# A change to a kernel

A Trainium2 kernel in raw Bass. Each change is traced through the code before it is run; then its result is given, and at the end why.

## The inputs

From the reference program:

~~~python
kernel_name = 'mk_perceiver_d2_seqx_r8_99a78a'
~~~

The reference program's inputs, by name, type and shape:

~~~text
x: float32 [16, 64, 128]
ctx_768: float32 [16, 1601, 96]
L0_xattn_Wq: float32 [128, 128]
L0_xattn_Wk: float32 [128, 96]
L0_xattn_Wv: float32 [128, 96]
L0_xattn_Wo: float32 [128, 128]
L0_attn_miu_x: float32 [1, 1, 128]
L0_attn_lam: float32 [5, 1, 1, 128]
L0_attn_A: float32 [128, 160]
L0_attn_Bp: float32 [5, 32, 128]
L0_attn_td_miu: float32 [1, 1, 128]
L0_attn_tdA: float32 [128, 64]
L0_attn_tdB: float32 [64, 128]
L0_attn_u: float32 [2, 64]
L0_attn_Wk: float32 [128, 128]
L0_attn_Wv: float32 [128, 128]
L0_attn_Wr: float32 [128, 128]
L0_attn_Wo: float32 [128, 128]
L0_attn_Wg1: float32 [128, 160]
L0_attn_Wg2: float32 [160, 128]
L0_attn_gamma: float32 [128]
L0_attn_beta: float32 [128]
L0_ffn_gate_w: float32 [8, 128]
L0_ffn_expert_w: float32 [8, 128, 128]
L1_xattn_W_d2v: float32 [128, 96]
L1_xattn_b_d2v: float32 [128]
L1_xattn_W_img: float32 [128, 128]
L1_xattn_b_img: float32 [128]
L1_xattn_W_txt: float32 [128, 128]
L1_xattn_b_txt: float32 [128]
L1_xattn_W_att0: float32 [64, 128]
L1_xattn_b_att0: float32 [64]
L1_xattn_W_att1: float32 [64, 128]
L1_xattn_b_att1: float32 [64]
L1_xattn_W_f1: float32 [512, 256]
L1_xattn_b_f1: float32 [512]
L1_xattn_W_f2: float32 [128, 512]
L1_xattn_b_f2: float32 [128]
L1_attn_wq: float32 [128, 128]
L1_attn_wk: float32 [128, 128]
L1_attn_wv: float32 [128, 128]
L1_ffn_combine_weights: float32 [1024, 8]
L1_ffn_top_idx: int32 [256, 8]
L1_ffn_W1: float32 [8, 128, 512]
L1_ffn_b1: float32 [8, 512]
L1_ffn_W2: float32 [8, 512, 128]
L1_ffn_b2: float32 [8, 128]
~~~

## The kernel

This version passes the check below. Parts that the changes do not touch are left out, as marked.

~~~python
from contextlib import ExitStack
import concourse.bass as bass
from concourse import mybir
F32 = mybir.dt.float32
F16 = mybir.dt.float16
BF16 = mybir.dt.bfloat16
I8 = mybir.dt.int8
I32 = mybir.dt.int32
ALU = mybir.AluOpType
ACT = mybir.ActivationFunctionType
AX = mybir.AxisListType
RMAX = bass.bass_isa.ReduceOp.max
P = 128
B, T, C = 16, 64, 128
N = B * T
NT = N // P
# ... lines 17 to 19 left out
BANK = 512
# ... lines 21 to 26 left out
class Marks:
    def __init__(self, engine, sem):
        self.engine, self.sem, self.n = engine, sem, 0
    def done(self, ins):
        self.n += 1
        ins.then_inc(self.sem, 1)
        return self.n
    def settle(self):
        self.engine.wait_ge(self.sem, self.n)
    def step(self, ins):
        self.done(ins)
        self.settle()
class Shared:
    pass
def ln_vector(k, vec):
# ... lines 42 to 48 left out
    nc.vector.tensor_scalar(k.rstd[:, :], k.mv[:, :, 1], LN_EPS, None, ALU.add).then_inc(k.ln_var, 1)
    vec.wait_ge(k.ln_root, r + 1)
    k.v.step(nc.vector.reciprocal(k.rstd[:, :], k.rstd[:, :]))
    for t in range(NT):
        nc.vector.tensor_scalar(k.XN[:, t, :], k.X[:, t, :], k.mv[:, t, 0:1], k.rstd[:, t:t + 1],
                                ALU.subtract, ALU.mult).then_inc(k.ln_rows, 1)
def ln_scalar(k, act, ps):
# ... lines 56 to 58 left out
    for half in range(2):
        act.wait_ge(k.ln_turned, 2 * r + half + 1)
        nc.scalar.copy(k.XNT[:, half * BANK:(half + 1) * BANK], ps[:, half, :]).then_inc(k.ln_cols, 1)
def ln_tensor(k, pe, ps):
    nc, r = k.nc, k.ln_round
    for half in range(2):
        for t in range(4 * half, 4 * half + 4):
            pe.wait_ge(k.ln_rows, NT * r + t + 1)
            last = nc.tensor.transpose(ps[:, half, (t % 4) * P:(t % 4 + 1) * P], k.XN[:, t, :], k.ident[:, :])
        last.then_inc(k.ln_turned, 1)
def views(tensor, *parts):
# ... lines 70 to 77 left out
        if len(shape) == 3:
            ap = ap.rearrange("p (a b c) -> p a b c", a=shape[0], b=shape[1])
        out.append(ap)
        at += n
# ... lines 82 to 88 stand in the diff
    for name, i, _ in BITNETS:
# ... lines 90 to 99 stand in the diff
def quantise_weight(k, w, q, i):
    nc, v = k.nc, k.v
    rows, cols = w.shape
    low = k.PB[2][0:rows, 0:cols]
    v.step(nc.vector.tensor_scalar(low, w, k.thr[0:rows, 8 + i:9 + i], None, ALU.is_lt))
    v.step(nc.vector.scalar_tensor_tensor(q, w, k.thr[0:rows, i:i + 1], low, ALU.is_gt, ALU.subtract))
def xattn0_queries(k, ctx, d):
    nc = k.nc
    Qr = k.Qr
    with nc.Block() as block:
        @block.sync
        def _(sp):
            for dst, src in k.loads_first:
                sp.dma_start(dst, src).then_inc(k.s_first, 16)
            sp.dma_start(k.CT[0][:, :], d["ctxT"][:, 0:KV]).then_inc(k.ct_full, 16)
            sp.dma_start(k.raw, d["pack_raw"]).then_inc(k.s_raw, 16)
            for dst, src in k.loads_rest:
                sp.dma_start(dst, src).then_inc(k.s_rest, 16)
            sp.wait_ge(k.s_rest, 16 * len(k.loads_rest))
        @block.tensor
        def _(pe):
            pe.wait_ge(k.s_first, 16 * len(k.loads_first))
            ln_tensor(k, pe, k.PS[:, 0:2, :])
            for g in range(4):
                for half in range(2):
                    pe.wait_ge(k.ln_cols, 2 * k.ln_round + half + 1)
                    last = nc.tensor.matmul(k.PS[0:96, 2 * (g % 2) + 2 + half, :], k.WqT3[:, g, :],
                                            k.XNT[:, half * BANK:(half + 1) * BANK], start=True, stop=True)
# ... lines 128 to 138 stand in the diff
            ln_vector(k, vec)
# ... lines 140 to 156 stand in the diff
                clear_values(k, j)
            k.p.step(nc.gpsimd.memset(k.AM[:, :], 0.0))
def clear_values(k, j):
    k.p.step(k.nc.gpsimd.memset(k.VX[j][:, :, :, :], 0.0))
# ... lines 161 to 165 left out
OWN = {10: 1, 11: 1, 12: 2}
# ... lines 167 to 170 left out
def max_pieces(c):
    if c in OWN:
        first = sum(n for x, n in OWN.items() if x < c)
        return range(first, first + OWN[c]), True
    first, n = sum(OWN.values()), len(MX) - sum(OWN.values())
    return (range(first + n * c // MAXSLOTS, first + n * (c + 1) // MAXSLOTS) if c < MAXSLOTS else range(0)), False
def xattn0_attend(k, ctx, d):
    nc = k.nc
    KX, VX, CT, K1, K2, PB, QX, PS = k.KX, k.VX, k.CT, k.K1, k.K2, k.PB, k.QX, k.PS
    PO, PJ = PS[:, 6, 0:256], PS[:, 7, :]
    sem = lambda name: ctx.enter_context(nc.semaphore(name))
    ct_full, kx_full, m_full = k.ct_full, sem("kx_full"), sem("m_full")
    kx_ones, raw_used, v_clear = sem("kx_ones"), sem("raw_used"), sem("v_clear")
    sp_tick = sem("sp_tick")
    kp_full, vp_full, fin_full, mx_full, s_full, pv_done, mt_full = [
        sem(x) for x in ("kp_full", "vp_full", "fin_full", "mx_full", "s_full", "pv_done", "mt_full")]
    k1_done, v_done, exp_done = sem("k1_done"), sem("v_done"), sem("exp_done")
    k2_done, mx_red, nm_ready, mrow_ready, po_evac, fin_done, absd = [
        sem(x) for x in ("k2_done", "mx_red", "nm_ready", "mrow_ready", "po_evac", "fin_done", "absd")]
# ... lines 190 to 202 left out
    with nc.Block() as block:
        @block.sync
        def _(sp):
            def wait(sem, count):
                sp.wait_ge(sem, count)
                sp.sem_inc(sp_tick, 1)
            def step(s, j, full=False):
                pr, mx, mn, fn = parts(s, full)
                if full or s < B - 1:
                    if full or s >= 2:
                        wait(vp_full, 4 * (s - 1))
                        wait(absd, s - 1)
                    wait(ct_full, 16 * (s + 1))
                    sp.dma_start(CT[(j + 1) % 3][:, :], d["ctxT"][:, bass.ds((s + 1) * KV, KV)]).then_inc(ct_full, 16)
                if pr:
                    wait(k2_done, 4 * s + 4)
                    if full or s >= 3:
                        wait(s_full, 26 * (s - 2))
                    if full or s >= 1:
                        wait(kx_full, KXN * s)
                    for q, src in enumerate((K1, K2, K1)):
                        for g in range(4):
                            sp.dma_start(KX[j][32 * q:32 * q + 32, g, :],
                                         src[j][32 * g:32 * g + 32, :]).then_inc(kx_full, 16)
                if mx:
                    wait(mrow_ready, s)
                    if full or s >= 2:
                        wait(m_full, 16 * (s - 1))
                    sp.dma_start(QX[96:97, bass.ds(s - 1, 1), :, :].rearrange("o b g n -> o (b g n)"),
                                 k.mrow[:, :]).then_inc(m_full, 16)
# ... lines 233 to 235 left out
        def _(pe):
            def step(s, j, full=False):
# ... lines 238 to 256 left out
                for c in range(NC):
# ... lines 258 to 272 left out
                    if pr and c in KSLOT:
                        n = KSLOT[c]
                        if n == 0:
                            pe.wait_ge(ct_full, 16 * b0 + 16)
# ... lines 277 to 285 left out
                    if pr and c in VSLOT:
# ... lines 287 to 289 left out
                        else:
                            pe.wait_ge(v_done, 4 * b0 + n)
                        for cc in range(4 * n, min(4 * n + 4, NC)):
                            last = nc.tensor.matmul(PJ[0:rows_of(cc), (cc % 4) * P:(cc % 4 + 1) * P],
# ... lines 294 to 302 stand in the diff
                            p, hf = MX[i]
                            if full or bm > 0 or i >= 2:
                                pe.wait_ge(mx_red, 16 * bm + i - 1)
                            for n in (2 * hf, 2 * hf + 1):
                                o, w = KPIECES[n]
                                last = nc.tensor.matmul(PS[:, n, 0:w],
                                                        QX[0:96, bass.ds(bm, 1), p // 2, (p % 2) * P:(p % 2 + 1) * P]
# ... lines 310 to 334 left out
        def _(act):
            def step(s, j, full=False):
                pr, mx, mn, fn = parts(s, full)
                b0, b2 = s, s - 2
                j2 = (j + 1) % 3
                for c in range(NC):
                    if mn:
                        for half in range(2):
                            act.wait_ge(s_full, 26 * b2 + 2 * c + half + 1)
                            if half == 0 and (full or s > 2 or c >= 3):
                                act.wait_ge(pv_done, 13 * b2 + c - 2)
                            kv = rows_of(c)
                            nc.scalar.activation(PB[(j2 + c) % 3][0:kv, BANK * half:BANK * half + BANK],
                                                 PS[0:kv, 4 + half, :], ACT.Exp, scale=scale).then_inc(exp_done, 1)
                    if pr and c in KSLOT:
                        n = KSLOT[c]
                        o, w = KPIECES[n]
                        act.wait_ge(kp_full, 4 * b0 + n + 1)
                        if full or s >= 3:
                            act.wait_ge(kx_full, KXN * (b0 - 2))
                        nc.scalar.copy(K1[j][:, o:o + w], PJ[:, 0:w]).then_inc(k1_done, 1)
                    if pr and c in VSLOT:
                        n = VSLOT[c]
                        act.wait_ge(vp_full, 4 * b0 + n + 1)
                        if full or s >= 3:
                            act.wait_ge(pv_done, NC * (b0 - 2))
                        elif s == 2:
                            act.wait_ge(v_clear, 1)
                        m, kv = (4, P) if n < 3 else (1, rows_of(NC - 1))
                        src = PJ[0:kv, 0:m * P].rearrange("p (x e) -> p x e", e=32)
                        dst = VX[j][0:kv, 4 * n:4 * n + m, :, :].rearrange("p c g e -> p (c g) e")
                        nc.scalar.copy(dst[:, :, 0:24], src[:, :, 0:24])
                        nc.scalar.copy(dst[:, :, 32:40], src[:, :, 24:32]).then_inc(v_done, 1)
            steps(act, step)
        @block.vector
        def _(vec):
            def step(s, j, full=False):
                pr, mx, mn, fn = parts(s, full)
                b0, b1, b3 = s, s - 1, s - 3
                for c in range(NC):
# ... lines 375 to 379 left out
                    if pr and c in KSLOT:
# ... lines 381 to 383 left out
                        nc.vector.tensor_tensor(K2[j][:, o:o + w], PJ[:, 0:w], K1[j][:, o:o + w],
                                                ALU.subtract).then_inc(k2_done, 1)
                    pieces, own = max_pieces(c)
                    if pr if own else mx:
                        if c == min(OWN) and mx:
                            vec.wait_ge(nm_ready, b1 + 1)
                        for i in pieces:
                            p, hf = MX[i]
                            vec.wait_ge(mx_full, 16 * (b0 if own else b1) + i + 1)
                            if hf == 0:
                                src = PS[:, 0:2, :]
                                nc.vector.tensor_reduce(k.MP[:, p, 0:1], src, AX.XY, ALU.max).then_inc(mx_red, 1)
                            else:
# ... lines 397 to 402 stand in the diff
                            quantise_weight(k, *piece)
                        if c == NC - 1:
                            nc.vector.tensor_copy(k.WA[:, 7:8], k.WA[:, 6:7]).then_inc(raw_used, 1)
                    if c == MAXSLOTS - 1 and mx:
# ... lines 407 to 409 left out
                        nc.vector.tensor_reduce(k.NM[:, :], k.MP[:, :, :], AX.X, ALU.max,
                                                negate=True).then_inc(nm_ready, 1)
                    if c == FIN and fn:
                        vec.wait_ge(fin_full, b3 + 1)
                        nc.vector.reciprocal(k.rden[:, :], PJ[:, T:2 * T]).then_inc(k.r_ready, 1)
                        vec.wait_ge(k.r_ready, b3 + 1)
# ... lines 416 to 422 left out
                    if c == ABSSLOT and pr:
                        vec.wait_ge(ct_full, 16 * b0 + 16)
                        nc.vector.tensor_reduce(k.AM[0:KD, bass.ds(b0, 1)], CT[j][:, :], AX.X, ALU.max,
# ... lines 426 to 430 left out
        def _(pool):
            for j in range(2):
                k.p.step(nc.gpsimd.memset(KX[j][96:97, :, :], 1.0))
            nc.gpsimd.memset(KX[2][96:97, :, :], 1.0).then_inc(kx_ones, 1)
            pool.wait_ge(kx_ones, 1)
            pool.wait_ge(raw_used, 1)
# ... lines 437 to 459 stand in the diff
    wd, wi, wt, wa0, wa1, wf1, wf2, we0, we1 = views(
        k.raw, (KD, P), (P, P), (P, P), (P, 64), (P, 64), (P, 2 * FF), (P, FF), (P, P), (P, P))
    k.bw = {"d2v": wd, "img": wi, "txt": wt, "att0": wa0, "att1": wa1, "f1": wf1, "f2": wf2}
    k.ternary = [(wi, k.qimg[:, :], 1), (wt, k.qtxt[:, :], 2),
# ... lines 464 to 469 left out
def xattn0(k, d):
    nc = k.nc
    with ExitStack() as ctx:
        def sb(name, shape, dt=F32):
            return ctx.enter_context(nc.sbuf_tensor(name, shape, dt))
        k.QX = sb("QX", [97, B, 4, 256], F16)
        k.KX = [sb(f"KX{j}", [97, 4, KV], F16) for j in range(3)]
        k.VX = [sb(f"VX{j}", [P, NC, 4, 64]) for j in range(3)]
        k.CT = [sb(f"CT{j}", [KD, KV]) for j in range(3)]
        k.K1 = [sb(f"K1_{j}", [P, KV], F16) for j in range(3)]
        k.K2 = [sb(f"K2_{j}", [P, KV], F16) for j in range(3)]
        k.PB = [sb(f"PB{j}", [P, 1024]) for j in range(3)]
        k.WA = sb("WA", [P, 8])
        k.raw = k.VX[2][:, :, :, :].rearrange("p c g e -> p (c g e)")[:, 0:RAW]
        raw_weights(k)
        k.Qr = k.PB[0][0:96, :].bitcast(F16).rearrange("p (a n) -> p a n", a=2)
        k.R = sb("R", [P, 256])
        k.MP = sb("MP", [P, 8, 2])
        k.NM = sb("NM", [P, 8])
# ... lines 489 to 496 stand in the diff
        project_and_add(k, k.AT, k.Wo0T[:, :])
L = 8
NB = T // L
# ... lines 500 to 502 left out
def rwkv(k):
    nc, ps = k.nc, k.PS
    with ExitStack() as ctx:
        def sb(name, shape, dt=F32):
            return ctx.enter_context(nc.sbuf_tensor(name, shape, dt))
        def sem(name):
            return ctx.enter_context(nc.semaphore(name))
# ... lines 510 to 514 left out
        KK, V, R, G = sb("KK", [C, N]), sb("V", [C, N]), sb("RR", [C, N]), sb("GG", [C, N])
# ... lines 516 to 519 left out
        Y = sb("Y", [C, N])
        E, F, KS, RT, DB = sb("E", [C, N]), sb("F", [C, N]), sb("KS", [C, N]), sb("RT", [C, N]), sb("DB", [C, N // L])
        KT = [t[:, :].rearrange("p (b t) -> p b t", b=B) for t in (XX, IN[0], IN[1], IN[3], IN[4], BA)]
        KT.append(sb("KT7", [C, B, T])[:, :, :])
        gstats, gmv, grstd = sb("gstats", [P, 2 * NT, 6]), sb("gmv", [P, 2 * NT, 2]), sb("grstd", [P, 2 * NT])
# ... lines 525 to 534 stand in the diff
            return ap.rearrange("p a n -> p (a n)")
        def blocks(ap):
            return ap.rearrange("p (m e) -> p m e", e=L)
        def batches(ap):
            return ap.rearrange("p (b t) -> p b t", b=B)
        with nc.Block() as block:
            @block.tensor
            def _(pe):
                def product(pr, rows, lhsT, rhs, signal, start=True, stop=True):
                    for half in range(2):
                        last = nc.tensor.matmul(pair(pr)[0:rows, half, :], lhsT, rhs[:, half * BANK:(half + 1) * BANK],
# ... lines 546 to 548 left out
                def earlier_blocks(m):
                    pe.wait_ge(kt_ready, m)
                    if m == 1:
                        pe.wait_ge(zeroed, 1)
# ... lines 553 to 559 left out
                    if m == NB - 1:
                        last.then_inc(at_full, 1)
# ... lines 562 to 590 left out
                for half in range(2):
                    cols = slice(half * BANK, (half + 1) * BANK)
# ... lines 593 to 603 left out
                for lag in range(L):
# ... lines 605 to 610 left out
                    for half in range((n + BANK - 1) // BANK):
                        w = min(BANK, n - half * BANK)
                        last = nc.tensor.matmul(pair(1 + lag % 2)[:, half, 0:w], k.headsum[:, :],
                                                PR[lag % 2][:, half * BANK:half * BANK + w], start=True, stop=True)
# ... lines 615 to 619 left out
                pe.wait_ge(at_used, 1)
                for b in range(B):
                    for n in range(2):
                        h = slice(64 * n, 64 * n + 64)
                        col = b * T + L
                        last = nc.tensor.matmul(pair(0)[h, col // BANK, col % BANK:col % BANK + T - L],
                                                VT[h, b, :], AS[h, b, L:T], start=True, stop=True)
                last.then_inc(yi_full, 1)
                pe.wait_ge(y_ready, 1)
                for half in range(2):
                    for t in range(4 * half, 4 * half + 4):
                        last = nc.tensor.transpose(pair(1)[:, half, (t % 4) * P:(t % 4 + 1) * P],
# ... lines 632 to 642 stand in the diff
                for j in range(NMIX):
                    act.wait_ge(h_full, j + 1)
                    out = HA[:, :].rearrange("p (n j) -> p n j", j=NMIX)[:, :, j]
                    nc.scalar.activation(out, flat(pair((1, 2, 3, 0, 1)[j]))[0:MIX, :], ACT.Tanh).then_inc(h_tanh, 1)
                act.wait_ge(w1_full, 1)
                nc.scalar.activation(WH[:, :], flat(pair(3))[0:64, :], ACT.Tanh).then_inc(w_tanh, 1)
                act.wait_ge(w2_full, 1)
                nc.scalar.activation(W[:, :], flat(pair(1)), ACT.Identity, bias=k.td_miu[:, 0:1]).then_inc(w_ready, 1)
# ... lines 651 to 654 left out
                nc.scalar.copy(V[:, :], flat(pair(2))).then_inc(copies, 1)
                act.wait_ge(r_full, 1)
                nc.scalar.copy(R[:, :], flat(pair(3))).then_inc(copies, 1)
                act.wait_ge(g1_full, 1)
                nc.scalar.activation(GH2[:, :], flat(pair(1))[0:MIX, :], ACT.Tanh).then_inc(g_tanh, 1)
                act.wait_ge(g1_full, 2)
                nc.scalar.activation(GH[:, :], flat(pair(0)), ACT.Tanh).then_inc(g_tanh, 1)
                act.wait_ge(g2_full, 1)
                nc.scalar.copy(G[:, :], flat(pair(2))).then_inc(copies, 1)
                act.wait_ge(vt_full, 1)
                nc.scalar.copy(VT[:, :, :].rearrange("p b c -> p (b c)"), flat(pair(3))).then_inc(copies, 1)
                act.wait_ge(at_full, 1)
                nc.scalar.copy(AS[:, :, L:T], batches(flat(pair(3)))[:, :, L:T]).then_inc(at_used, 1)
                act.wait_ge(var_ready, 1)
                nc.scalar.activation(grstd[:, :], gmv[:, :, 1], ACT.Sqrt, bias=k.gn_eps[:, 0:1]).then_inc(var_root, 1)
            @block.gpsimd
            def _(pool):
# ... lines 672 to 687 left out
                for m in range(1, NB):
                    w = (m - 1) * L
                    own = nc.gpsimd.tensor_copy(KT[m - 1][:, :, w:m * L], ks[:, :, w:m * L])
                    if m == 1:
                        own.then_inc(kt_ready, 1)
# ... lines 693 to 698 left out
            def _(vec):
# ... lines 700 to 707 left out
                for s in range(NMIX):
# ... lines 709 to 711 left out
                    nc.vector.tensor_tensor(IN[s][:, :], TMP[:, :], k.XNT[:, :], ALU.add).then_inc(in_ready, 1)
# ... lines 713 to 717 left out
                nc.vector.tensor_tensor(KK[:, :], flat(pair(0)), EK[:, :], ALU.mult).then_inc(kk_ready, 1)
# ... lines 719 to 738 left out
                for lag in range(1, L):
                    w = L - lag
                    if lag == 2:
                        vec.wait_ge(copies, 4)
                        nc.vector.memset(flat(pair(3)), 0.0).then_inc(zeroed, 1)
# ... lines 744 to 752 left out
                vec.wait_ge(yi_full, 1)
                yt, yi = batches(Y[:, :])[:, :, L:T], batches(flat(pair(0)))[:, :, L:T]
                nc.vector.tensor_tensor(yt, yt, yi, ALU.add).then_inc(y_ready, 1)
                heads = [(t, n, pair(1)[:, t // 4, (t % 4) * P + 64 * n:(t % 4) * P + 64 * n + 64])
                         for t in range(NT) for n in range(2)]
                for t, n, y in heads:
                    if n == 0 and t % 4 == 0:
                        vec.wait_ge(yt_full, t // 4 + 1)
                    v.done(nc.vector.bn_stats(gstats[:, 2 * t + n, :], y))
                v.settle()
                for i in range(2 * NT - 1):
                    v.done(nc.vector.bn_aggr(gmv[:, i, :], gstats[:, i, :]))
# ... lines 765 to 779 stand in the diff
        def sb(name, shape, dt=F32):
            return ctx.enter_context(nc.sbuf_tensor(name, shape, dt))
        def sem(name):
            return ctx.enter_context(nc.semaphore(name))
        SC, EQ, OH = sb("SC", [P, NT, EX]), sb("EQ", [P, NT, EX]), sb("OH", [P, NT, EX])
        MXS = sb("MXS", [P, NT])
        gate_full, gate_read, ex_full, ex_used = [sem(x) for x in "gate_full gate_read ex_full ex_used".split()]
        def banks(t):
            return ps[:, 2 * (t % 4):2 * (t % 4) + 2, :]
        with nc.Block() as block:
# ... lines 790 to 861 left out
def vision(k, d):
    nc, ps, V, Q3 = k.nc, k.PS, k.V, k.Q3
    ct_full = k.vision_loads
# ... lines 865 to 867 left out
    for level in range(3):
        base = B * level
        with ExitStack() as ctx:
            def sb(name, shape, dt=F32):
                return ctx.enter_context(nc.sbuf_tensor(f"{name}_{level}", shape, dt))
# ... lines 873 to 881 left out
                        def step(b, j, turn, full):
                            if full or b >= 2:
                                sp.wait_ge(ct_full[j], 16 * turn)
                                sp.sem_inc(k.tick, 1)
                            sp.dma_start(V[0:KD, bass.ds(b, 1), 0:KV].rearrange("p b n -> p (b n)"),
                                         d["ctxT"][:, bass.ds(b * KV, KV)]).then_inc(ct_full[j], 16)
# ... lines 888 to 911 left out
                    def step(b, j, turn, full):
                        quantise(b, j, turn, full)
                        if level < 2 and (full or b >= 2):
                            largest(b - 2)
                        if level == 2:
                            vec.wait_ge(qi_ready, base + b + 1)
                            nc.vector.tensor_copy(Q3[:, bass.ds(b, 1), cut:KV].rearrange("p b n -> p (b n)"),
                                                  QI[j][:, cut:KV]).then_inc(qc_ready, 1)
# ... lines 920 to 927 left out
                    def step(b, j, turn, full):
                        pool.wait_ge(qi_ready, base + b + 1)
                        pool.sem_inc(k.pool_tick, 1)
                        if level < 2:
                            if full or b >= 2:
                                pool.wait_ge(layer_full, base + b - 1)
                                pool.sem_inc(k.pool_tick, 1)
                            nc.gpsimd.tensor_copy(QB[j][0:rows, 0:cut], QI[j][0:rows, 0:cut]).then_inc(qb_ready, 1)
                        else:
                            nc.gpsimd.tensor_copy(Q3[:, bass.ds(b, 1), 0:cut].rearrange("p b n -> p (b n)"),
                                                  QI[j][:, 0:cut]).then_inc(qb_ready, 1)
# ... lines 939 to 941 left out
                    def step(b, j, turn, full):
                        pe.wait_ge(qb_ready, base + b + 1)
                        pe.wait_ge(qc_ready, base + b + 1)
                        if full or b >= 2:
                            pe.wait_ge(v_ready, base + b - 1)
                        if level < 2:
                            for n, (o, w) in enumerate(KPIECES):
                                last = nc.tensor.matmul(four(j)[:, n, 0:w], weights[:, :], QB[j][0:rows, o:o + w],
                                                        start=True, stop=True)
                        else:
                            turned = four(j).rearrange("p a n -> p (a n)").bitcast(BF16)
                            for c in range(NC):
                                last = nc.tensor.transpose(
                                    turned[0:rows_of(c), c * P:(c + 1) * P],
                                    Q3[:, bass.ds(b, 1), c * P:c * P + rows_of(c)].rearrange("p b n -> p (b n)"),
                                    k.ident16[:, :])
                        last.then_inc(layer_full, 1)
# ... lines 959 to 982 left out
                    def step(b, j, turn, full):
                        if level == 2:
                            collect(b, j)
                            return
                        cast(b, j, turn, full)
                        if full or b >= 1:
                            collect(b - 1, 1 - j)
# ... lines 990 to 998 left out
    nc, ps = k.nc, k.PS
# ... lines 1000 to 1030 left out
def image_attention(k, d, a):
    nc, ps = k.nc, k.PS
    with ExitStack() as ctx:
        def sb(name, shape, dt=F32):
            return ctx.enter_context(nc.sbuf_tensor(f"{name}_{a}", shape, dt))
        def sem(name):
            return ctx.enter_context(nc.semaphore(f"{name}_{a}"))
# ... lines 1038 to 1051 left out
        with nc.Block() as block:
# ... lines 1053 to 1127 left out
            def _(vec):
# ... lines 1129 to 1134 left out
                for half in range(2):
                    cols = slice(half * BANK, (half + 1) * BANK)
# ... lines 1137 to 1166 left out
def quantised_ffn(k):
    nc, ps = k.nc, k.PS
    with ExitStack() as ctx:
        def sb(name, shape, dt=F32):
            return ctx.enter_context(nc.sbuf_tensor(name, shape, dt))
        def sem(name):
            return ctx.enter_context(nc.semaphore(name))
# ... lines 1174 to 1181 left out
        with nc.Block() as block:
            @block.tensor
            def _(pe):
                pe.wait_ge(in_ready, 1)
                for m in range(4):
                    for half in range(2):
                        cols = slice(half * BANK, (half + 1) * BANK)
# ... lines 1189 to 1212 left out
            def _(vec):
# ... lines 1214 to 1236 left out
                xs = k.X[:, :, :].rearrange("p t c -> p (t c)")
                v.step(nc.vector.scalar_tensor_tensor(xs, ps[:, 0:2, :].rearrange("p a n -> p (a n)"),
                                                      k.osc[:, 5:6], xs, ALU.mult, ALU.add))
def xattn1(k, d):
    nc = k.nc
    with ExitStack() as ctx:
        def sb(name, shape, dt=F32):
            return ctx.enter_context(nc.sbuf_tensor(name, shape, dt))
        k.FU = sb("FU", [P, N])
        k.TQ = sb("TQ", [P, N], BF16)
        k.T8 = sb("T8", [P, N], I8)
        k.amx, k.amx4 = sb("amx", [P, 2]), sb("amx4", [P, 4])
        k.AM2 = sb("AM2", [P, 2 * B])
        k.avg = sb("avg", [P, B])
        k.txt = [ctx.enter_context(nc.semaphore(x)) for x in ("txt_in", "txt_full", "txt_amax", "txt_ready")]
        k.vision_loads = [ctx.enter_context(nc.semaphore(x)) for x in ("ctq_even", "ctq_odd")]
        k.vision_sems = [ctx.enter_context(nc.semaphore(x)) for x in (
            "qi_ready qb_ready qc_ready layer_full v_ready amax_done scaled").split()]
        with ExitStack() as large:
            k.V = large.enter_context(nc.sbuf_tensor("VS", [P, B, SLOT], F32))
            k.Q3 = large.enter_context(nc.sbuf_tensor("Q3", [P, B, KV], BF16))
            vision(k, d)
            text_queries(k)
            image_attention(k, d, 0)
            image_attention(k, d, 1)
        quantised_ffn(k)
def xattn_self(k):
    nc, ps = k.nc, k.PS
    with ExitStack() as ctx:
        def sb(name, shape, dt=F32):
            return ctx.enter_context(nc.sbuf_tensor(name, shape, dt))
        def sem(name):
            return ctx.enter_context(nc.semaphore(name))
        QT, KTT, VV = sb("QTs", [C, N]), sb("KTs", [C, N]), sb("VVs", [T, B, C])
        S, A = sb("Ss", [P, PAIRS, T]), sb("As", [P, PAIRS, T])
        AT = sb("ATs", [T, PAIRS, P])
        mx, den = sb("mxs", [P, PAIRS]), sb("dens", [P, PAIRS])
        qk_full, qk_copied, v_full, s_full, s_ready, e_done, a_ready, t_full, t_copied, o_full = [sem(x) for x in (
            "qk_full qk_copied vs_full ss_full ss_ready es_done as_ready ts_full ts_copied os_full").split()]
        with nc.Block() as block:
# ... lines 1277 to 1327 left out
            def _(vec):
# ... lines 1329 to 1343 left out
                xs = k.X[:, :, :].rearrange("p t c -> p (t c)")
                v.step(nc.vector.tensor_tensor(xs, xs, ps[:, 6:8, :].rearrange("p a n -> p (a n)"), ALU.add))
        k.ln_round += 1
def expert_loads(k, ctx, d):
    def sb(name, shape):
        return ctx.enter_context(k.nc.sbuf_tensor(name, shape, F32))
# ... lines 1350 to 1353 left out
def moe(k):
    nc, ps, W1, W2, CW = k.nc, k.PS, k.W1, k.W2, k.CW
    with ExitStack() as ctx:
        def sb(name, shape, dt=F32):
            return ctx.enter_context(nc.sbuf_tensor(name, shape, dt))
        def sem(name):
            return ctx.enter_context(nc.semaphore(name))
# ... lines 1361 to 1370 left out
        with nc.Block() as block:
            @block.tensor
            def _(pe):
# ... lines 1374 to 1376 left out
                def hidden(e, pieces=range(MT)):
                    pe.wait_ge(w_split, 2 * e + 1)
                    for m in pieces:
# ... lines 1380 to 1382 left out
                        cols = slice(m * P, (m + 1) * P)
# ... lines 1384 to 1389 left out
                def output(e, tiles=range(NT)):
# ... lines 1391 to 1395 left out
                    for t in tiles:
                        cols = slice(t * P, (t + 1) * P)
# ... lines 1398 to 1424 left out
            def _(act):
# ... lines 1426 to 1439 left out
                nc.scalar.copy(CWT[:, :], ps[0:EX, 0:2, :].rearrange("p a n -> p (a n)")).then_inc(cwt_ready, 1)
            @block.gpsimd
            def _(pool):
                pool.wait_ge(k.experts_in, loaded)
                for e in range(EX):
                    for w, wh, wl in ((W1[:, e, :], W1H[:, e, :], W1L[:, e, :]),
                                      (W2[:, e, :, :], W2H[:, e, :, :], W2L[:, e, :, :])):
                        k.p.step(nc.gpsimd.tensor_copy(wh, w))
                        nc.gpsimd.tensor_tensor(wl, w, wh, ALU.subtract).then_inc(w_split, 1)
            @block.vector
            def _(vec):
# ... lines 1451 to 1455 left out
                nc.vector.tensor_tensor(XL[:, :], k.XNT[:, :], XH[:, :], ALU.subtract).then_inc(x_split, 1)
# ... lines 1457 to 1459 left out
                def low_halves(e):
                    for m in range(MT):
# ... lines 1462 to 1464 left out
                        nc.vector.tensor_tensor(HL[e % 2][:, m, :], HG[e % 2][:, m, :], HH[e % 2][:, m, :],
                                                ALU.subtract).then_inc(hl_ready, 1)
                low_halves(0)
                for e in range(EX):
                    if e + 1 < EX:
                        low_halves(e + 1)
                    else:
                        vec.wait_ge(bias_full, 1)
                        vec.wait_ge(y_used, NT * e)
                        xs = k.X[:, :, :].rearrange("p t c -> p (t c)")
                        v.step(nc.vector.tensor_tensor(xs, xs, ps[:, 2:4, :].rearrange("p a n -> p (a n)"), ALU.add))
                    if e >= 1:
                        vec.wait_ge(y_used, NT * e)
                    for t in range(NT):
                        if t % 4 == 0:
                            vec.wait_ge(y_full, 2 * e + t // 4 + 1)
                        nc.vector.scalar_tensor_tensor(
                            k.X[:, t, :], ps[:, 4 + 2 * (e % 2) + t // 4, (t % 4) * C:(t % 4 + 1) * C],
                            CW[:, t, e:e + 1], k.X[:, t, :], ALU.mult, ALU.add).then_inc(y_used, 1)
                vec.wait_ge(y_used, NT * EX)
        k.ln_round += 1
def store_stage(k, out):
    nc = k.nc
    with nc.Block() as block:
        @block.sync
        def _(sp):
# ... lines 1491 to 1497 stand in the diff
    with ExitStack() as ctx:
        def sb(name, shape, dt=F32):
            return ctx.enter_context(nc.sbuf_tensor(name, shape, dt))
        def sem(name):
            return ctx.enter_context(nc.semaphore(name))
        k.PS = ctx.enter_context(nc.psum_tensor("PS", [P, 8, BANK], F32))
        k.X = sb("X", [P, NT, C])
        k.XN = sb("XN", [P, NT, C])
# ... lines 1506 to 1515 left out
        k.wsc, k.thr = sb("wsc", [P, 8]), sb("thr", [P, 16])
        pack_all = sb("pack_all", [P, 5 * P + 8 + 9 + T + NT])
        k.ident, k.ones, k.inv_count, k.bcols, k.WqT2, k.WkT2, k.WvT2, k.causal, k.tokid = views(
            pack_all, (P, P), (P, P), (P, 8), (P, 9), (P, C), (P, C), (P, C), (P, T), (P, NT))
# ... lines 1520 to 1528 left out
        k.WqT3, k.hmask, k.WkT, k.WvT = views(pack_first, (C, 4, 96), (96, 4), (KD, P), (KD, P))
        early_parts = [(P, C), (P, 2, 4, P), (C, NMIX * MIX), (MIX, NMIX, C), (C, 64), (64, C), (C, C), (C, C), (C, C),
                       (C, C), (C, 160), (P, C), (MIX, C), (P, P), (C, 10), (P, 1), (C, EX), (C, EX, C), (P, EX)]
        pack_early = early.enter_context(nc.sbuf_tensor("pack_early", [P, d["pack_early"].shape[1]], F32))
        (k.Wo0T, k.pick, k.mixA, k.mixB, k.tdA, k.tdB, k.WkT1, k.WvT1, k.WrT1, k.Wo1T, k.Wg1, k.Wg2a, k.Wg2b,
         k.headsum, k.cols, k.gn_eps, k.gateT, k.EWT, k.rank) = views(pack_early, *early_parts)
        k.miu_x, k.td_miu, k.u, k.gamma, k.beta = [k.cols[:, i:i + 1] for i in range(5)]
        k.lam = k.cols[:, 5:10]
        k.g_local, k.g_all, k.tick, k.pool_tick = sem("g_local"), sem("g_all"), sem("tick"), sem("pool_tick")
        k.g_rounds_v = k.g_rounds_p = 0
        k.ln_var, k.ln_root, k.ln_rows, k.ln_turned, k.ln_cols = [
            sem(x) for x in ("ln_var", "ln_root", "ln_rows", "ln_turned", "ln_cols")]
        k.s_first, k.s_raw, k.s_rest, k.s_out, k.o_full, k.lists_in, k.experts_in = [
            sem(x) for x in ("s_first", "s_raw", "s_rest", "s_out", "o_full", "lists_in", "experts_in")]
        k.v = Marks(nc.vector, sem("vector_steps"))
        k.a = Marks(nc.scalar, sem("scalar_steps"))
        k.p = Marks(nc.gpsimd, sem("pool_steps"))
        k.loads_first = [(k.X[:, :, :], d["x"].rearrange("b q c -> (b q) c").rearrange("(t p) c -> p t c", p=P)),
# ... lines 1547 to 1566 stand in the diff
        flat = [v.reshape(v.shape[0], -1) for v in arrays]
        return np.concatenate([np.pad(v, ((0, P - v.shape[0]), (0, 0))) for v in flat], axis=1)
    d = {"x": a["x"]}
    d["ctxT"] = a["ctx_768"].transpose(2, 0, 1).reshape(KD, B * KV)
    wq = np.broadcast_to(a["L0_xattn_Wq"].T.reshape(C, 4, 1, 32), (C, 4, 3, 32))
# ... lines 1572 to 1599 left out
    inv_count = np.broadcast_to((1.0 / count).astype(np.float32), (P, 8))
# ... lines 1601 to 1627 left out
~~~

## The check

Each version is built for the chip and then run in the instruction-level simulator with its race detector on. The run must end, and the outputs must be finite and agree with the reference within bounds. A version can fail by a data race, a semaphore race, a deadlock, NaN or inf, wrong values, a read of memory that it has not written, or a refusal by the build. The simulator fills memory that was never written with NaN and refuses most reads of bytes that still belong to an earlier tile. The race detector takes semaphore waits and drains, with what follows from them, as order. Queue order serves between TensorE's matmuls and transposes, except in the row-tile case below; on another engine it does not order a compute instruction's write after an earlier compute instruction's read, whatever the distance. It also counts as data races, when nothing orders them, two engines on one PSUM bank and 32-partition quadrant, reads included; two matmuls from different row tiles of one tiling mode into one bank and quadrant; and two Pool instructions in which different Q7 cores both read or both write the same 16 partitions, the cores being counted from each operand's start partition. A wait on an engine's compute instruction covers its earlier compute instructions. Most reads of SBUF or PSUM bytes last written under another tensor's name are refused, padding included.

## Change 1, to the kernel above

~~~diff
--- before.py
+++ after.py
@@ -82,7 +82,7 @@
     return out
 BITNETS = [("d2v", 0, KD * P), ("img", 1, P * P), ("txt", 2, P * P), ("att0", 3, 64 * P), ("att1", 4, 64 * P),
            ("f1", 5, 512 * 256), ("f2", 6, 512 * P)]
-def weight_scales(k, vec):
+def weight_sums(k, vec):
     nc, v = k.nc, k.v
     v.step(nc.vector.memset(k.WA[:, :], 0.0))
     vec.wait_ge(k.s_raw, 16)
@@ -90,10 +90,12 @@
         w = k.bw[name]
         v.done(nc.vector.tensor_reduce(k.WA[0:w.shape[0], i:i + 1], w, AX.X, ALU.add, apply_absolute_value=True))
     v.settle()
-    vec.wait_ge(k.s_rest, 16 * len(k.loads_rest))
     nc.vector.tensor_copy(k.WA[:, 7:8], k.WA[:, 6:7]).then_inc(k.w_sums, 1)
+def weight_scales(k, vec):
+    nc, v = k.nc, k.v
     vec.wait_ge(k.w_total, 1)
-    v.step(nc.vector.tensor_tensor(k.wsc[:, :], k.PS[:, 0, 0:8], k.inv_count[:, :], ALU.mult))
+    nc.vector.tensor_tensor(k.wsc[:, :], k.PS[:, 0, 0:8], k.inv_count[:, :], ALU.mult).then_inc(k.w_sums, 1)
+    vec.wait_ge(k.w_sums, 2)
     v.step(nc.vector.tensor_scalar(k.wsc[:, :], k.wsc[:, :], 1e-5, None, ALU.max))
     v.done(nc.vector.tensor_scalar(k.thr[:, 0:8], k.wsc[:, :], 0.5, None, ALU.mult))
     v.step(nc.vector.tensor_scalar(k.thr[:, 8:16], k.wsc[:, :], -0.5, None, ALU.mult))
@@ -128,11 +130,15 @@
                 last.then_inc(k.q_full, 1)
                 if g >= 1:
                     pe.wait_ge(k.q_split, g)
-            pe.wait_ge(k.w_sums, 1)
-            nc.tensor.matmul(k.PS[:, 0, 0:8], k.ones[:, :], k.WA[:, :], start=True, stop=True).then_inc(k.w_total, 1)
         @block.scalar
         def _(act):
             ln_scalar(k, act, k.PS[:, 0:2, :])
+            for g in range(4):
+                act.wait_ge(k.q_full, g + 1)
+                if g >= 2:
+                    act.wait_ge(k.q_masked, 4 * (g - 1))
+                nc.scalar.copy(Qr[:, g % 2, :].rearrange("p (a n) -> p a n", a=2),
+                               k.PS[0:96, 2 * (g % 2) + 2:2 * (g % 2) + 4, :]).then_inc(k.q_high, 1)
         @block.vector
         def _(vec):
             vec.wait_ge(k.s_first, 16 * len(k.loads_first))
@@ -140,17 +146,15 @@
             for g in range(4):
                 ps = k.PS[0:96, 2 * (g % 2) + 2:2 * (g % 2) + 4, :]
                 qr = Qr[:, g % 2, :].rearrange("p (a n) -> p a n", a=2)
-                vec.wait_ge(k.q_full, g + 1)
-                k.v.step(nc.vector.tensor_copy(qr[:, :, :], ps))
+                vec.wait_ge(k.q_high, g + 1)
                 nc.vector.tensor_tensor(qr[64:96, :, :], ps[64:96, :, :], qr[64:96, :, :],
                                         ALU.subtract).then_inc(k.q_split, 1)
                 vec.wait_ge(k.q_split, g + 1)
                 for h in range(4):
-                    k.v.done(nc.vector.tensor_scalar(k.QX[0:96, :, g, h * T:(h + 1) * T],
-                                                     Qr[:, g % 2, :].rearrange("p (b q) -> p b q", b=B),
-                                                     k.hmask[:, h:h + 1], None, ALU.mult))
-            k.v.settle()
-            weight_scales(k, vec)
+                    nc.vector.tensor_scalar(k.QX[0:96, :, g, h * T:(h + 1) * T],
+                                            Qr[:, g % 2, :].rearrange("p (b q) -> p b q", b=B),
+                                            k.hmask[:, h:h + 1], None, ALU.mult).then_inc(k.q_masked, 1)
+            vec.wait_ge(k.q_masked, 16)
         @block.gpsimd
         def _(pool):
             for j in range(2):
@@ -294,9 +298,15 @@
                                                     CT[j][:, cc * P:cc * P + rows_of(cc)], k.WvT[:, :],
                                                     start=True, stop=True)
                         last.then_inc(vp_full, 1)
+                    if not full and s == 0 and c == 6:
+                        pe.wait_ge(k.w_sums, 1)
+                        nc.tensor.matmul(PS[:, 0, 0:8], k.ones[:, :], k.WA[:, :], start=True,
+                                         stop=True).then_inc(k.w_total, 1)
                     pieces, own = max_pieces(c)
                     if pr if own else mx:
                         bm, jm = (b0, j) if own else (b1, j1)
+                        if not full and s == 0 and c == min(OWN):
+                            pe.wait_ge(k.w_sums, 2)
                         if c in (0, min(OWN)):
                             pe.wait_ge(kx_full, KXN * bm + KXN)
                         for i in pieces:
@@ -397,6 +407,10 @@
                                 w = KV - 2 * BANK
                                 src = PS[:, 2:4, :].rearrange("p a n -> p (a n)")[:, 0:w]
                                 nc.vector.tensor_reduce(k.MP[:, p, 1:2], src, AX.X, ALU.max).then_inc(mx_red, 1)
+                    if not full and s == 0 and c == 5:
+                        weight_sums(k, vec)
+                    if not full and s == 0 and c == 6:
+                        weight_scales(k, vec)
                     if not full and s == 0 and c >= 7:
                         for piece in k.ternary[(c - 7) * len(k.ternary) // (NC - 7):
                                                (c - 6) * len(k.ternary) // (NC - 7)]:
@@ -437,23 +451,26 @@
             clear_values(k, 2)
             nc.gpsimd.memset(k.gmax[:, :], 0.0).then_inc(v_clear, 1)
             pool.wait_ge(v_clear, 1)
+def project_tiles(k, lhsT, wT, half):
+    for t in range(4 * half, 4 * half + 4):
+        last = k.nc.tensor.matmul(k.PS[:, half, (t % 4) * P:(t % 4 + 1) * P], lhsT[:, t * P:(t + 1) * P], wT,
+                                  start=True, stop=True)
+    last.then_inc(k.o_full, 1)
+def add_tiles(k, vec):
+    for half in range(2):
+        vec.wait_ge(k.o_full, 2 * k.add_round + half + 1)
+        xs = k.X[:, 4 * half:4 * half + 4, :].rearrange("p t c -> p (t c)")
+        k.v.done(k.nc.vector.tensor_tensor(xs, xs, k.PS[:, half, :], ALU.add))
+    k.v.settle()
 def project_and_add(k, lhsT, wT):
-    nc, r = k.nc, k.add_round
-    with nc.Block() as block:
+    with k.nc.Block() as block:
         @block.tensor
         def _(pe):
-            for t in range(NT):
-                last = nc.tensor.matmul(k.PS[:, t // 4, (t % 4) * P:(t % 4 + 1) * P], lhsT[:, t * P:(t + 1) * P],
-                                        wT, start=True, stop=True)
-                if t % 4 == 3:
-                    last.then_inc(k.o_full, 1)
+            for half in range(2):
+                project_tiles(k, lhsT, wT, half)
         @block.vector
         def _(vec):
-            for half in range(2):
-                vec.wait_ge(k.o_full, 2 * r + half + 1)
-                xs = k.X[:, 4 * half:4 * half + 4, :].rearrange("p t c -> p (t c)")
-                k.v.done(nc.vector.tensor_tensor(xs, xs, k.PS[:, half, :], ALU.add))
-            k.v.settle()
+            add_tiles(k, vec)
     k.add_round += 1
 RAW = 18 * P
 def raw_weights(k):
@@ -489,8 +506,9 @@
         k.mrow = sb("mrow", [8, P], F16)
         k.rden = sb("rden", [P, T])
         k.AT = k.XNT
-        k.q_full, k.q_split, k.r_ready, k.ct_full, k.w_sums, k.w_total = [ctx.enter_context(nc.semaphore(name)) for name in (
-            "q_full", "q_split", "r_ready", "ct_full", "w_sums", "w_total")]
+        k.q_full, k.q_high, k.q_split, k.q_masked, k.r_ready, k.ct_full, k.w_sums, k.w_total = [
+            ctx.enter_context(nc.semaphore(name)) for name in (
+                "q_full", "q_high", "q_split", "q_masked", "r_ready", "ct_full", "w_sums", "w_total")]
         xattn0_queries(k, ctx, d)
         k.ln_round += 1
         xattn0_attend(k, ctx, d)
@@ -525,10 +543,10 @@
         AS = sb("AS", [P, B, T])
         (xx_ready, h_full, h_tanh, miu_full, in_ready, w1_full, w_tanh, k_full, w2_full, w_ready, wm_ready, exps,
          kk_ready, v_full, r_full, copies, g1_full, g_tanh, g2_full, vt_full, pr_ready, lag_full, lag_used, kt_ready,
-         at_full, at_used, yi_full, y_ready, yt_full, yn_ready, yc_full, var_ready, var_root, zeroed) = [sem(x) for x in (
+         at_full, at_used, yi_full, y_ready, yt_full, yn_ready, yc_full, var_ready, var_root, zeroed, gated) = [sem(x) for x in (
              "xx_ready h_full h_tanh miu_full in_ready w1_full w_tanh k_full w2_full w_ready wm_ready exps kk_ready "
              "v_full r_full copies g1_full g_tanh g2_full vt_full pr_ready lag_full lag_used kt_ready at_full "
-             "at_used yi_full y_ready yt_full yn_ready yc_full var_ready var_root zeroed").split()]
+             "at_used yi_full y_ready yt_full yn_ready yc_full var_ready var_root zeroed gated").split()]
         def pair(i):
             return ps[:, 2 * i:2 * i + 2, :]
         def flat(ap):
@@ -632,11 +650,14 @@
                                                    Y[:, t * P:(t + 1) * P], k.ident[:, :])
                     last.then_inc(yt_full, 1)
                 for half in range(2):
+                    pe.wait_ge(yn_ready, half + 1)
                     for t in range(4 * half, 4 * half + 4):
-                        pe.wait_ge(yn_ready, 2 * t + 2)
                         last = nc.tensor.transpose(pair(2)[:, half, (t % 4) * P:(t % 4 + 1) * P], k.XN[:, t, :],
                                                    k.ident[:, :])
                     last.then_inc(yc_full, 1)
+                for half in range(2):
+                    pe.wait_ge(gated, half + 1)
+                    project_tiles(k, Y, k.Wo1T, half)
             @block.scalar
             def _(act):
                 ln_scalar(k, act, ps[:, 0:2, :])
@@ -765,15 +786,22 @@
                 nc.vector.bn_aggr(gmv[:, 2 * NT - 1, :], gstats[:, 2 * NT - 1, :]).then_inc(var_ready, 1)
                 vec.wait_ge(var_root, 1)
                 v.step(nc.vector.reciprocal(grstd[:, :], grstd[:, :]))
-                for t, n, y in heads:
-                    i = 2 * t + n
-                    nc.vector.tensor_scalar(k.XN[:, t, 64 * n:64 * n + 64], y, gmv[:, i, 0:1], grstd[:, i:i + 1],
-                                            ALU.subtract, ALU.mult).then_inc(yn_ready, 1)
-                vec.wait_ge(yc_full, 2)
-                v.step(nc.vector.tensor_scalar(Y[:, :], flat(pair(2)), k.gamma[:, 0:1], k.beta[:, 0:1], ALU.mult, ALU.add))
-                v.step(nc.vector.tensor_tensor(Y[:, :], Y[:, :], G[:, :], ALU.mult))
+                for half in range(2):
+                    own = slice(NT * half, NT * half + NT)
+                    x = k.XN[:, 4 * half:4 * half + 4, :].rearrange("p t (n c) -> p (t n) c", n=2)
+                    y = pair(1)[:, half, :].rearrange("p (h c) -> p h c", c=64)
+                    v.step(nc.vector.tensor_tensor(x, y, gmv[:, own, 0:1].broadcast_to([P, NT, 64]), ALU.subtract))
+                    nc.vector.tensor_tensor(x, x, grstd[:, own].unsqueeze(2).broadcast_to([P, NT, 64]),
+                                            ALU.mult).then_inc(yn_ready, 1)
+                for half in range(2):
+                    cols = slice(half * BANK, (half + 1) * BANK)
+                    vec.wait_ge(yc_full, half + 1)
+                    v.step(nc.vector.tensor_scalar(Y[:, cols], pair(2)[:, half, :], k.gamma[:, 0:1], k.beta[:, 0:1],
+                                                   ALU.mult, ALU.add))
+                    nc.vector.tensor_tensor(Y[:, cols], Y[:, cols], G[:, cols], ALU.mult).then_inc(gated, 1)
+                add_tiles(k, vec)
         k.ln_round += 1
-        project_and_add(k, Y, k.Wo1T[:, :])
+        k.add_round += 1
 def expert_ffn(k):
     nc, ps = k.nc, k.PS
     with ExitStack() as ctx:
@@ -1491,7 +1519,6 @@
             sp.dma_start(out.rearrange("b q c -> (b q) c").rearrange("(t p) c -> p t c", p=P),
                          k.X[:, :, :]).then_inc(k.s_out, 16)
             sp.wait_ge(k.s_out, 16)
-STAGES = "123456"
 def perceiver_kernel(nc, d, out):
     k = Shared()
     k.nc, k.ln_round, k.add_round = nc, 0, 0
@@ -1547,20 +1574,14 @@
                          (pack_all[:, :], d["pack_all"]), (pack_first[:, :], d["pack_first"])]
         k.loads_rest = [(pack_early[:, :], d["pack_early"]), (k.ident16[:, :], d["c_ident16"]),
                         (k.b_f2[:, :], d["b_f2"].broadcast_to([P, C]))]
-        if "1" in STAGES:
-            xattn0(k, d)
-        if "2" in STAGES:
-            rwkv(k)
-        if "3" in STAGES:
-            expert_ffn(k)
+        xattn0(k, d)
+        rwkv(k)
+        expert_ffn(k)
         early.close()
-        if "4" in STAGES:
-            xattn1(k, d)
+        xattn1(k, d)
         expert_loads(k, ctx, d)
-        if "5" in STAGES:
-            xattn_self(k)
-        if "6" in STAGES:
-            moe(k)
+        xattn_self(k)
+        moe(k)
         store_stage(k, out)
 def layouts(np, a):
     def pack(*arrays):
~~~

### Trace

1. Hunks in order.
 - `weight_scales` is split. `weight_sums` writes `WA` and raises `w_sums` to 1. `weight_scales` reads bank 0, writes `wsc` and `thr`, and raises `w_sums` to 2. The `s_rest` wait goes.
 - Query block: the ones matmul leaves PE. The copy of PSUM banks 2-5 into `Qr` moves from Vector to Scalar. New semaphores are `q_high` and `q_masked`.
 - Attend, PE: the ones matmul into `PS[:, 0, 0:8]` stands at s=0, c=6, with a wait for `w_sums` 2 at c=10.
 - Attend, Vector: sums at c=5, scales at c=6.
 - `project_and_add` is split into `project_tiles` and `add_tiles`.
 - rwkv: `gated` is added, `yn_ready` counts 2 instead of 16, normalisation goes by half, and the projection (banks 0, 1) joins the block.
 - `STAGES` is removed.

2. Query block, Scalar's turn. g=0: Scalar waits `q_full` 1, reads banks 2-3 and writes `Qr[:,0]`, 96 by 2 by 512 on both sides. g=1: banks 4-5 into `Qr[:,1]`. g=2: it first waits `q_masked` 4*(2-1)=4, which is all four masks of g=0; g=3 waits 8, those of g=1. Those masks are the last readers of the slot, and the Vector subtract into `qr[64:96]` precedes them through `q_split`. Overwriting `Qr` early is excluded by `act.wait_ge(k.q_masked, 4 * (g - 1))`.

3. Could PE overwrite a bank that Scalar is still reading? Before group g+1 PE passes `pe.wait_ge(k.q_split, g)`, so Vector's subtract of group g-1 is complete. Vector issued that subtract after `vec.wait_ge(k.q_high, g + 1)` for its own group, so Scalar's read is covered too. Group g+1 reuses exactly the banks of g-1.
 Could Scalar and Vector meet in one bank? For one g, Vector reads only after `q_high`. Scalar's next group is in the other pair, and its group after that needs `q_full`, which hangs on `q_split`. The Trainium skill's page on PSUM counts read against read as a collision; here no such pair is left unordered. ScalarE may read PSUM and write fp16 to SBUF.

4. End of the query block: 4 groups of 4 masks make 16, matching `vec.wait_ge(k.q_masked, 16)`. PE's removed wait for `w_sums` went with its matmul, and Vector's `w_total` wait moved with `weight_scales`, so neither is orphaned.

5. The dropped `s_rest` wait: what did it guard? `inv_count` and `ones` are views of `pack_all`, which is in `loads_first`; both PE and Vector waited `s_first`. For the later weights SP itself ends with `sp.wait_ge(k.s_rest, 16 * len(k.loads_rest))`. `raw` is still guarded by `vec.wait_ge(k.s_raw, 16)`, in front of every reduce.

6. Does anything touch `raw`, which lies in `VX[2]`, before c=5? Scalar writes `VX[2]` at s=2 behind `v_clear` 1, and Pool clears it behind `raw_used`, raised at c=NC-1 of s=0. The printed Pool loop in the query block runs over two buffers, but its header is left out. `quantise_weight` starts at c=7, after scales at c=6, and uses `PB[2]`, which the Exp step reaches only once mn holds. Good.

7. Is there a cycle at s=0? Vector at c=5 waits only for `s_raw` and its own steps, after its K slots up to 5, which need PE's work up to c=5. PE at c=6 runs its V piece, then waits `w_sums` 1 and issues the matmul. Vector at c=6 waits `w_total`. PE at c=10 waits `w_sums` 2, given by Vector at c=6. Every wait points backwards. The left-out PE lines hold the remaining slot waits.

8. Bank 0 at s=0: the maxima write banks 0-3. With mx false at s=0 the first is c=10 (`OWN`). PE passes `pe.wait_ge(k.w_sums, 2)` there, so Vector's read of `PS[:, 0, 0:8]` is finished. Apart from the ones matmul, earlier c at s=0 use bank 7 (PJ). LN's use of banks 0-1 ended with the previous block.
 `WA`: column 7 is written again at c=NC-1; Vector has waited `w_total`, so PE's read is over. `wsc` is written, `w_sums` 2 awaited, then changed in place. `w_sums` 1 cannot be confused with 2, since the second increment needs `w_total`, hence PE's wait.

9. rwkv normalisation, half 0: `own` = 0:8, t = 0..3, x = [P, 8, 64] with (t n) index 2t+n, matching the index of `gmv`. Half 1: `own` = 8:16, t = 4..7. y is bank 2 or 3, 512 = 8*64. The subtract takes one PSUM input and one SBUF input; the multiply has two SBUF inputs on the same partitions. `v.step` orders the pair. Both `yt_full` counts were awaited by the statistics loop. Same arithmetic, so values stand. `broadcast_to` and `unsqueeze` on SBUF views are builder calls; `broadcast_to` stands in `b_f2`, while `unsqueeze` is not printed elsewhere.

10. PE waits `yn_ready` 1, then 2, and two increments exist. It transposes into banks 4, then 5. Vector at `yc_full` 1 reads bank 4 while PE may write bank 5: distinct. Vector writes `Y[:, cols]`; PE's earlier transposes of all of `Y` ended before `yt_full` 2. `G` is covered by `copies` 4, already awaited.

11. The merged projection: PE waits `gated` 1, reads `Y[:, 0:512]` and writes bank 0 while Vector may write columns 512 onward and read bank 5. Bank 0's last reader was the Vector add that raised `y_ready`, awaited by PE before the Y transposes. Half 1 waits `gated` 2. `add_tiles`: `add_round` is 1 after stage one, so the waits are 3 and 4 on `o_full`, which stood at 2. Vector reads bank 0 after 3, while PE writes bank 1. `k.add_round += 1` follows the block. The X write comes after LN's reads, chained through `ln_rows`, PE, and later Vector waits. `k.Wo1T` is a [C, C] view and serves as an operand unsliced.

12. `STAGES`: all printed uses are removed together. Space does not change; three semaphores are added.

13. Weighing: no fault appears in the printed lines. The riskiest new access is the ones matmul into bank 0 in the middle of attend, closed by `pe.wait_ge(k.w_sums, 2)` before the first maxima. The merged projection into bank 0 comes next, closed by `y_ready` and `gated`. What remains is the unseen slot waits and the `unsqueeze` call. The forecast is a pass.

Verdict before the run: it passes the check (chance of passing: 89 in 100).

### Result

The version passed the check.

## Why change 1 passed

A near version failed with a data race:

~~~text
PsumBankConflict: PSUM bank conflict (core 0): PE WRITE(PS) and the earlier DVE READ(PS) both use PSUM bank 0, partitions 0-31, and nothing orders them: the earlier instruction is DVE instruction #60 and engine PE is only synchronized with DVE instructions through #59.
Prior Instruction I-3979 : DVE TensorTensor wait:S[w_total]>=1 out=[dt.float32@wsc_set:[[8, 128], [1, 8]]] in=[dt.float32@PS_set:[[4096, 128], [1, 8]], dt.float32@pack_all_set+256:[[729, 128], [1, 8]]] op=AluOpType.mult  update:S[vector_steps]++1
[cut]
~~~

From that version to this one (the hunks that bear on the fault; 7 others are left out):

~~~diff
--- before.py
+++ after.py
@@ -95,5 +95,6 @@
     nc, v = k.nc, k.v
     vec.wait_ge(k.w_total, 1)
-    v.step(nc.vector.tensor_tensor(k.wsc[:, :], k.PS[:, 0, 0:8], k.inv_count[:, :], ALU.mult))
+    nc.vector.tensor_tensor(k.wsc[:, :], k.PS[:, 0, 0:8], k.inv_count[:, :], ALU.mult).then_inc(k.w_sums, 1)
+    vec.wait_ge(k.w_sums, 2)
     v.step(nc.vector.tensor_scalar(k.wsc[:, :], k.wsc[:, :], 1e-5, None, ALU.max))
     v.done(nc.vector.tensor_scalar(k.thr[:, 0:8], k.wsc[:, :], 0.5, None, ALU.mult))
@@ -305,4 +306,6 @@
                     if pr if own else mx:
                         bm, jm = (b0, j) if own else (b1, j1)
+                        if not full and s == 0 and c == min(OWN):
+                            pe.wait_ge(k.w_sums, 2)
                         if c in (0, min(OWN)):
                             pe.wait_ge(kx_full, KXN * bm + KXN)
~~~

The change is most easily broken at the weight-scale matmul, moved into the attend loop. At s=0, c=6, PE writes `PS[:, 0, 0:8]`; Vector reads it with the `tensor_tensor` into `k.wsc`. At c=10, `min(OWN)`, PE writes maxima matmuls, the first of which take bank 0. Something must order Vector's read before that write. Here the read itself carries `.then_inc(k.w_sums, 1)`, and PE runs `pe.wait_ge(k.w_sums, 2)` at `c == min(OWN)`.

The near version lacks both lines: its read was a `v.step`, so it updated only `vector_steps`, on which no printed PE line waits. Its message names that read, I-3979, `wait:S[w_total]>=1`, `update:S[vector_steps]++1`, against a PE write of bank 0, with PE synchronized only through DVE #59 while the read is #60. The #59 is likely the `w_sums` copy. The PE instruction is cut; likely it is the first maxima matmul at c=10.

The deciding rule is in the message and the check: two engines on one bank and quadrant need an order, reads included. The PSUM page of the Trainium skill says the chip raises `PSUM_COLLISION` when they coincide. Before the change, the ones matmul and its read closed the query block, ahead of every maxima matmul.

The trace in hindsight. The forecast was right. Step 8 decided it: it names the read of `PS[:, 0, 0:8]`, the first maxima at c=10 and `pe.wait_ge(k.w_sums, 2)`; step 7 shows that this wait makes no cycle.

The numbers recount: 16 masks, `q_masked` 4 and 8, `gated` 1 and 2, `o_full` 3 and 4 after 2, x = [P, 8, 64]. One remark is false: step 6 says that the header of the Pool loop in the query block is left out, but `for j in range(2):` is printed as the last line of that hunk. Its conclusion stands.

The wait for `copies` 4 in step 10 is printed, under `if lag == 2:`. Step 7 rested on left-out lines (PE's other slot waits); step 9 took `unsqueeze` on trust. The pass settles these for the build and the simulator; the chip was not run.

To carry over. When a matmul and the Vector read of its PSUM bank move into a loop that reuses the bank, check that the engine writing next is ordered after that read, as by a wait on a semaphore raised by the read itself or by a later Vector compute instruction, and not only after an earlier instruction.
